# A change to a kernel

A Trainium2 kernel in Tile. Each change is traced through the code before it is run; then its result is given, and at the end why.

## The reference

~~~python
import numpy as np
import jax
import jax.numpy as jnp
def _softmax(x, axis=-1):
    return jax.nn.softmax(x, axis=axis)
def _gelu(x):
    return jax.nn.gelu(x, approximate=True)
def _silu(x):
    return jax.nn.silu(x)
def _sigmoid(x):
    return jax.nn.sigmoid(x)
def _layernorm(x, axis=-1, eps=1e-05):
    m = jnp.mean(x, axis=axis, keepdims=True)
    v = jnp.var(x, axis=axis, keepdims=True)
    return (x - m) / jnp.sqrt(v + eps)
def _scatter_add(tgt, idx, src, axis=0):
    return tgt.at[idx].add(src)
def _segment_sum(src, seg, n):
    return jax.ops.segment_sum(src, seg, n)
kernel_name = 'mk_seq_preln_d1_jaxref_r4_332231'
def setup_inputs(seed: int=0):
    np.random.seed(seed)
    _w = jnp.asarray
    def _L0_attn_setup():
        import jax, jax.numpy as jnp
        import numpy as np
        B, S, QD = (2, 1024, 512)
        H, D = (32, 64)
        INNER = H * D
        key = jax.random.key(seed)
        ks = jax.random.split(key, 6)
        scale = 1.0 / np.sqrt(QD)
        return {'hidden_states': jax.random.normal(ks[0], (B, S, QD), dtype=jnp.float32), 'Wq': jax.random.normal(ks[1], (QD, INNER), dtype=jnp.float32) * scale, 'Wk': jax.random.normal(ks[2], (QD, INNER), dtype=jnp.float32) * scale, 'Wv': jax.random.normal(ks[3], (QD, INNER), dtype=jnp.float32) * scale, 'Wo': jax.random.normal(ks[4], (INNER, QD), dtype=jnp.float32) * (1.0 / np.sqrt(INNER)), 'bo': jax.random.normal(ks[5], (QD,), dtype=jnp.float32) * 0.01}
    _L0_attn_in = _L0_attn_setup()
    def _L0_ffn_setup():
        import jax, jax.numpy as jnp
        import numpy as np
        E, TOP_K, D, H = (8, 2, 512, 352)
        B, S = (2, 512)
        key = jax.random.key(seed)
        ks = jax.random.split(key, 8)
        x = jax.random.normal(ks[0], (B, S, D), dtype=jnp.float32)
        gate_w = jax.random.normal(ks[1], (E, D), dtype=jnp.float32) * (1.0 / np.sqrt(D))
        gate_b = jax.random.normal(ks[2], (E,), dtype=jnp.float32) * 0.01
        bias = jnp.zeros((E,), dtype=jnp.float32)
        w1 = jax.random.normal(ks[3], (E, H, D), dtype=jnp.float32) * (1.0 / np.sqrt(D))
        b1 = jax.random.normal(ks[4], (E, H), dtype=jnp.float32) * 0.01
        w2 = jax.random.normal(ks[5], (E, D, H), dtype=jnp.float32) * (1.0 / np.sqrt(H))
        b2 = jax.random.normal(ks[6], (E, D), dtype=jnp.float32) * 0.01
        return {'x': x, 'gate_w': gate_w, 'gate_b': gate_b, 'bias': bias, 'w1': w1, 'b1': b1, 'w2': w2, 'b2': b2}
    _L0_ffn_in = _L0_ffn_setup()
    _d = {'L0_attn_hidden_states': _L0_attn_in['hidden_states'], 'L0_attn_Wq': _L0_attn_in['Wq'], 'L0_attn_Wk': _L0_attn_in['Wk'], 'L0_attn_Wv': _L0_attn_in['Wv'], 'L0_attn_Wo': _L0_attn_in['Wo'], 'L0_attn_bo': _L0_attn_in['bo'], 'L0_ffn_gate_w': _L0_ffn_in['gate_w'], 'L0_ffn_gate_b': _L0_ffn_in['gate_b'], 'L0_ffn_bias': _L0_ffn_in['bias'], 'L0_ffn_w1': _L0_ffn_in['w1'], 'L0_ffn_b1': _L0_ffn_in['b1'], 'L0_ffn_w2': _L0_ffn_in['w2'], 'L0_ffn_b2': _L0_ffn_in['b2']}
    _x0 = _d['L0_attn_hidden_states']
    _d['L0_attn_hidden_states'] = jax.random.normal(jax.random.fold_in(jax.random.key(seed), 1), (1, 2048, 512), dtype=_x0.dtype)
    del _x0
    return _d
def reference(L0_attn_hidden_states, L0_attn_Wq, L0_attn_Wk, L0_attn_Wv, L0_attn_Wo, L0_attn_bo, L0_ffn_gate_w, L0_ffn_gate_b, L0_ffn_bias, L0_ffn_w1, L0_ffn_b1, L0_ffn_w2, L0_ffn_b2):
    def _L0_attn_ref(hidden_states, Wq, Wk, Wv, Wo, bo):
        import jax, jax.numpy as jnp
        import numpy as np
        B, S, QD = (2, 1024, 512)
        H, D = (32, 64)
        INNER = H * D
        b, s, _ = hidden_states.shape
        def proj(W):
            return (hidden_states @ W).reshape(b, s, H, D).transpose(0, 2, 1, 3)
        q = jax.nn.relu(proj(Wq))
        k = jax.nn.relu(proj(Wk))
        v = proj(Wv)
        kv = jnp.einsum('bhsd,bhse->bhde', k, v)
        qkv = jnp.einsum('bhsd,bhde->bhse', q, kv)
        key_sum = k.sum(axis=2)
        normalizer = jnp.einsum('bhsd,bhd->bhs', q, key_sum)
        normalizer = jnp.clip(normalizer, 1e-06, None)[..., None]
        out = qkv / normalizer
        out = out.transpose(0, 2, 1, 3).reshape(b, s, INNER)
        return out @ Wo + bo
    def _L0_ffn_ref(x, gate_w, gate_b, bias, w1, b1, w2, b2):
        import jax, jax.numpy as jnp
        import numpy as np
        E, TOP_K, D, H = (8, 2, 512, 352)
        B, S = (2, 512)
        b, s, d = x.shape
        xf = x.reshape(-1, d)
        scores = xf @ gate_w.T + gate_b + bias
        top_scores, top_idx = jax.lax.top_k(scores, TOP_K)
        gates = jax.nn.softmax(top_scores, axis=-1)
        comb = jnp.sum(jax.nn.one_hot(top_idx, E, dtype=gates.dtype) * gates[..., None], axis=1)
        h = jax.nn.silu(jnp.einsum('td,ehd->teh', xf, w1) + b1)
        y = jnp.einsum('teh,edh->ted', h, w2) + b2
        out = jnp.einsum('ted,te->td', y, comb)
        return out.reshape(b, s, d)
    x = L0_attn_hidden_states
    x = x + _L0_attn_ref(_layernorm(x, axis=-1), L0_attn_Wq, L0_attn_Wk, L0_attn_Wv, L0_attn_Wo, L0_attn_bo)
    x = x + _L0_ffn_ref(_layernorm(x, axis=-1), L0_ffn_gate_w, L0_ffn_gate_b, L0_ffn_bias, L0_ffn_w1, L0_ffn_b1, L0_ffn_w2, L0_ffn_b2)
    return x
_drawn_inputs = setup_inputs
def setup_inputs(seed=0):
    import zlib
    import numpy as np
    out = dict(_drawn_inputs(seed))
    spreads = {'L0_ffn_bias': (0.0, 0.1)}
    factors = {'L0_ffn_b1': 8.0, 'L0_ffn_b2': 8.0}
    for name, (base, spread) in spreads.items():
        noise = np.random.default_rng([zlib.crc32(name.encode()), seed]).standard_normal(out[name].shape)
        drawn = base * np.exp(spread * noise) if base else spread * noise
        out[name] = jnp.asarray(drawn.astype(out[name].dtype))
    for name, factor in factors.items():
        out[name] = (out[name] * factor).astype(out[name].dtype)
    return out
~~~

## The kernel

This version passes the check below.

~~~python
from contextlib import ExitStack
import concourse.bass as bass
import concourse.tile as tile
from concourse import mybir
from concourse.bass import ds, ts
from concourse.masks import make_identity
from concourse._compat import with_exitstack
FP = mybir.dt.float32
FR = mybir.dt.float32r
BF = mybir.dt.bfloat16
I32 = mybir.dt.int32
U32 = mybir.dt.uint32
AF = mybir.ActivationFunctionType
ALU = mybir.AluOpType
AX = mybir.AxisListType
PSUM = bass.MemoryType.PSUM
DRAM = bass.MemoryType.DRAM
P = 128
N_TRASH = P
@with_exitstack
def linear_attention__then__moe_kernel(
    ctx: ExitStack,
    tc: tile.TileContext,
    x: bass.AP,
    wq: bass.AP,
    wk: bass.AP,
    wv: bass.AP,
    wo: bass.AP,
    bo: bass.AP,
    gate_w: bass.AP,
    gate_b: bass.AP,
    bias: bass.AP,
    w1: bass.AP,
    b1: bass.AP,
    w2: bass.AP,
    b2: bass.AP,
    out: bass.AP,
):
    nc = tc.nc
    S, C = x.shape
    INNER = wq.shape[1]
    E, HF = b1.shape
    D = 64
    CC = C // P
    NT = S // P
    TB = 512
    TT = TB // P
    NB = S // TB
    QW = 512
    NQ = INNER // QW
    PP = QW // P
    HQ = QW // D
    NH = -(-HF // P)
    HL = HF - (NH - 1) * P
    NTT = 2 * NT + E - 1
    J = NT
    EPS = 1e-5
    F1B = 3
    G1 = 8
    F1 = -(-(2 * G1 * P - E * (P - 1)) // P) // 2 * 2
    assert E * J == P
    const = ctx.enter_context(tc.tile_pool(name="const", bufs=1))
    fp1 = ctx.enter_context(tc.tile_pool(name="fp1", bufs=1))
    dram = ctx.enter_context(tc.tile_pool(name="dram", bufs=1, space=DRAM))
    ps = ctx.enter_context(tc.tile_pool(name="ps", bufs=2, space=PSUM))
    KB = 256
    W1N = E * CC * HF
    W2N = E * NH * C
    AREA = 2 * W1N + W2N
    area = const.tile([P, AREA], FR, name="area")
    def region(kb, n):
        return area[:, kb * KB : kb * KB + n]
    xT = [
        region(k0, 16 * KB).rearrange("p (l c s) -> p l c s", l=2, c=CC) for k0 in (0, 16, 32, 88)
    ]
    slot_s = [
        region(k0, 16 * KB).rearrange("p (c l n) -> p c l n", c=CC, l=2) for k0 in (48, 104)
    ]
    slot_n = [
        region(k0, 16 * KB).rearrange("p (c l n) -> p c l n", c=CC, l=2) for k0 in (64, 120)
    ]
    kvt = region(80, 4 * KB).rearrange("p (l a b) -> p l a b", l=2, a=PP)
    stage = region(84, 4 * KB).rearrange("p (l n) -> p l n", l=2)
    wos = [region(k0, 4 * KB).rearrange("p (l n) -> p l n", l=2) for k0 in (80, 84)]
    w1a = [
        area[:, l * W1N : (l + 1) * W1N].rearrange("p (e c h) -> p e c h", e=E, c=CC)
        for l in range(2)
    ]
    w1f = [area[:, l * W1N : (l + 1) * W1N] for l in range(2)]
    w2h = area[:, 2 * W1N :].rearrange("p (e k n) -> p e k n", e=E, k=NH)
    xnd = dram.tile([NT, P, 2, C], FR, name="xnd")
    kvd = dram.tile([NQ, P, 2, PP, P], FR, name="kvd")
    x1d = dram.tile([NT, P, C], FP, name="x1d")
    w1d = dram.tile([2, P, W1N], FR, name="w1d")
    xg_d = dram.tile([S, C + E], FP, name="xg_d")
    xg_1 = dram.tile([G1 * P, C + E], FP, name="xg_1")
    hd = dram.tile([F1, P, HF], FP, name="hd")
    def acc_bank(name):
        return ps.tile([P, 512], FP, tag="acc", bufs=4, name=name)
    def mm_bank(name):
        return ps.tile([P, 512], FP, tag="mm", bufs=2, name=name)
    def aux_bank(name):
        return ps.tile([P, 512], FP, tag="aux", bufs=2, name=name)
    def mm3(o, lhs, rhs, start, stop):
        (lh, ll), (rh, rl) = lhs, rhs
        nc.tensor.matmul(o, lh, rh, start=start, stop=False)
        nc.tensor.matmul(o, lh, rl, start=False, stop=False)
        nc.tensor.matmul(o, ll, rh, start=False, stop=stop)
    def split(hi, lo, src):
        nc.scalar.copy(hi, src)
        nc.vector.tensor_sub(lo, src, hi.bitcast(FP))
    def words(engine, o, i):
        engine.dma_start(o.bitcast(FP), i.bitcast(FP))
    ident = const.tile([P, P], FP, name="ident")
    make_identity(nc, ident)
    eps = const.tile([P, 1], FP, name="eps")
    nc.vector.memset(eps, EPS)
    nc.scalar.activation(const.tile([P, 1], FP, tag="sd", bufs=2, name="sd"), eps, AF.Sqrt)
    rc = ctx.enter_context(tc.tile_pool(name="rc", bufs=1))
    frp = ctx.enter_context(tc.tile_pool(name="frp", bufs=1))
    attn = ExitStack()
    fpb = attn.enter_context(tc.tile_pool(name="fpb", bufs=1))
    frw = attn.enter_context(tc.tile_pool(name="frw", bufs=1))
    xs = {}
    def load_x(t):
        xs[t] = fpb.tile([P, C], FP, tag="x", bufs=3, name="xt")
        nc.sync.dma_start(xs[t], x[ts(t, P), :])
    raws = {}
    def raw_load(key, src):
        raws[key] = fpb.tile([P, 512], FP, tag="raw", bufs=4, name="raw")
        nc.sync.dma_start(raws[key], src)
    def raw_split(key, hi, lo):
        split(hi, lo, raws.pop(key))
    load_x(0)
    for c in range(CC):
        raw_load(("k", 0, c), wk[ts(c, P), ts(0, QW)])
    load_x(1)
    def norm(xt, dst, on_act=False):
        st = const.tile([P, 6], FP, tag="st", bufs=2, name="st")
        nc.vector.bn_stats(st, xt)
        mv = const.tile([P, 2], FP, tag="mv", bufs=2, name="mv")
        nc.vector.bn_aggr(mv, st)
        sd = const.tile([P, 1], FP, tag="sd", bufs=2, name="sd")
        nc.scalar.activation(sd, mv[:, 1:2], AF.Sqrt, bias=eps)
        rs = const.tile([P, 1], FP, tag="rs", bufs=2, name="rs")
        nc.vector.reciprocal(rs, sd)
        if on_act:
            mr = const.tile([P, 1], FP, tag="mr", bufs=2, name="mr")
            nc.vector.tensor_scalar(mr, mv[:, 0:1], rs, -1.0, ALU.mult, ALU.mult)
            nc.scalar.activation(dst, xt, AF.Identity, bias=mr, scale=rs)
        else:
            nc.vector.tensor_scalar(dst, xt, mv[:, 0:1], rs, ALU.subtract, ALU.mult)
    def transpose4(src, name):
        tp = aux_bank(name)
        tp3 = tp.rearrange("p (c s) -> p c s", c=4)
        for c in range(4):
            nc.tensor.transpose(tp3[:, c, :], src[:, ts(c, P)], ident)
        return tp3
    xns, gacc, kts, kacc = {}, {}, {}, {}
    def a_norm(t):
        xn = fpb.tile([P, C], FP, tag="xn", bufs=3, name="xn")
        norm(xs.pop(t), xn)
        xns[t] = frw.tile([P, 2, C], FR, tag="xs", bufs=3, name="xn_hl")
        split(xns[t][:, 0, :], xns[t][:, 1, :], xn)
        words(nc.sync, xnd[t], xns[t])
        tp3 = transpose4(xn, "xtp")
        b, tt = divmod(t, TT)
        split(xT[b][:, 0, :, ts(tt, P)], xT[b][:, 1, :, ts(tt, P)], tp3)
    def a_xn(s):
        xns[s] = frw.tile([P, 2, C], FR, tag="xs", bufs=3, name="xn_hl")
        words(nc.sync, xns[s], xnd[s % NT])
    def xt_parts(t, c):
        b, tt = divmod(t, TT)
        return xT[b][:, 0, c, ts(tt, P)], xT[b][:, 1, c, ts(tt, P)]
    def parts(slot, c):
        return slot[:, c, 0, :], slot[:, c, 1, :]
    def a_k(s):
        j, t = divmod(s, NT)
        pk = mm_bank("pk")
        for c in range(CC):
            mm3(pk, xt_parts(t, c), parts(slot_s[j % 2], c), c == 0, c == CC - 1)
        k = frp.tile([P, 2, QW], FR, tag="kk", bufs=2, name="k")
        nc.scalar.activation(k[:, 0, :], pk, AF.Relu)
        nc.vector.scalar_tensor_tensor(
            k[:, 1, :], pk, 0.0, k[:, 0, :].bitcast(FP), ALU.max, ALU.subtract
        )
        kts[s] = k
        if t == 0:
            kacc[j] = fpb.tile([P, QW], FP, tag="kacc", bufs=2, name="kacc")
            nc.vector.tensor_scalar_max(kacc[j], pk, 0.0)
        else:
            nc.vector.scalar_tensor_tensor(kacc[j], pk, 0.0, kacc[j], ALU.max, ALU.add)
    def a_g(s):
        j, t = divmod(s, NT)
        if t == 0:
            gacc[j] = [acc_bank(f"g{c}") for c in range(CC)]
        k, xn = kts.pop(s), xns.pop(s)
        for c in range(CC):
            mm3(
                gacc[j][c], (xn[:, 0, ts(c, P)], xn[:, 1, ts(c, P)]), (k[:, 0, :], k[:, 1, :]),
                t == 0, t == NT - 1,
            )
        if t == NT - 1:
            for c in range(CC):
                split(slot_n[1][:, c, 0, :], slot_n[1][:, c, 1, :], gacc[j][c])
    ksb = {}
    def a_kv(j):
        pkv = aux_bank("pkv").rearrange("p (a b) -> p a b", a=PP)
        for p in range(PP):
            for c in range(CC):
                w, g = slot_n[0][:, c], slot_n[1][:, c]
                mm3(
                    pkv[:, p, :], (w[:, 0, ts(p, P)], w[:, 1, ts(p, P)]),
                    (g[:, 0, ts(p, P)], g[:, 1, ts(p, P)]), c == 0, c == CC - 1,
                )
        for r in range(0, P, D):
            o = slice(r, r + D)
            split(kvt[o, 0, :, o], kvt[o, 1, :, o], pkv[o, :, o])
        words(nc.sync, kvd[j], kvt)
        pks = aux_bank("pks")
        nc.tensor.matmul(pks, ones, kacc[j], start=True, stop=True)
        ksb[j] = fpb.tile([P, QW], FP, tag="ksb", bufs=NQ, name="ksb")
        nc.scalar.copy(ksb[j], pks)
    qs, qTs, x1s, xn2s, x2Ts, ms = {}, {}, {}, {}, {}, {}
    def b_x1(s):
        j, t = divmod(s, NT)
        x1s[s] = fpb.tile([P, C], FP, tag="x1", bufs=4, name="x1")
        if j == 0:
            nc.sync.dma_start(x1s[s], x[ts(t, P), :])
            nc.gpsimd.tensor_add(x1s[s], x1s[s], bo_b)
        else:
            nc.sync.dma_start(x1s[s], x1d[t])
    def b_q(s):
        j, t = divmod(s, NT)
        pq = mm_bank("pq")
        for c in range(CC):
            mm3(pq, xt_parts(t, c), parts(slot_s[j % 2], c), c == 0, c == CC - 1)
        q = fpb.tile([P, QW], FP, tag="x", bufs=3, name="q")
        nc.scalar.activation(q, pq, AF.Relu)
        qs[s] = q
    def b_n(s):
        j, t = divmod(s, NT)
        q = qs[s]
        q3 = q.rearrange("p (h d) -> p h d", h=HQ)
        qk = fpb.tile([P, QW], FP, tag="kacc", bufs=2, name="qk")
        (nc.gpsimd if j == NQ - 1 else nc.vector).tensor_mul(qk, q, ksb[j])
        n = rc.tile([P, HQ, 1], FP, tag="n", bufs=2, name="n")
        nc.vector.tensor_reduce(n, qk.rearrange("p (h d) -> p h d", h=HQ), AX.X, ALU.add)
        nc.vector.tensor_scalar_max(n, n, 1e-6)
        nc.vector.reciprocal(n, n)
        qn = fpb.tile([P, QW], FP, tag="xn", bufs=3, name="qn")
        nc.vector.tensor_tensor(
            qn.rearrange("p (h d) -> p h d", h=HQ), q3, n.to_broadcast([P, HQ, D]), ALU.mult
        )
        qs[s] = qn
    def b_t(s):
        tp3 = transpose4(qs.pop(s), "qtp")
        qT = frw.tile([P, 2, PP, P], FR, tag="xs", bufs=3, name="qT")
        split(qT[:, 0], qT[:, 1], tp3)
        qTs[s] = qT
    def b_m(j, p):
        if p == 0:
            ms[j] = frp.tile([P, 2, PP, P], FR, tag="kk", bufs=2, name="kv_sb")
            words(nc.sync, ms[j], kvd[j])
        kv, w = ms[j], wos[p % 2]
        raw_split(("o", j, p), w[:, 0, :], w[:, 1, :])
        pm = aux_bank("pm")
        mm3(pm, (kv[:, 0, p, :], kv[:, 1, p, :]), (w[:, 0, :], w[:, 1, :]), True, True)
        m = slot_n[j % 2][:, p]
        split(m[:, 0, :], m[:, 1, :], pm)
    def b_o(s):
        j, t = divmod(s, NT)
        po = acc_bank("po")
        qT = qTs.pop(s)
        for p in range(PP):
            mm3(po, (qT[:, 0, p, :], qT[:, 1, p, :]), parts(slot_n[j % 2], p), p == 0, p == PP - 1)
        x1 = x1s[s]
        nc.vector.tensor_add(x1, x1, po)
        if j < NQ - 1:
            nc.sync.dma_start(x1d[t], x1s.pop(s))
        else:
            nc.sync.dma_start(out[ts(t, P), :], x1)
            xn2 = fp1.tile([P, C], FP, tag="f1", bufs=F1B, name="xn2")
            norm(x1s.pop(s), xn2, on_act=True)
            nc.sync.dma_start(xg_d[ts(t, P), 0:C], xn2)
            if t < G1:
                nc.sync.dma_start(xg_1[ts(t, P), 0:C], xn2)
            xn2s[t] = xn2
    def b_t2(t):
        tp3 = transpose4(xn2s.pop(t), "x2tp")
        x2T = frp.tile([P, CC, P], FP, tag="kk", bufs=2, name="x2T")
        nc.scalar.copy(x2T, tp3)
        x2Ts[t] = x2T
    route, mks = {}, {}
    def b_s(t):
        x2T = x2Ts.pop(t)
        pg = acc_bank("pg")
        for c in range(CC):
            nc.tensor.matmul(pg[:, 0:E], x2T[:, c, :], gw[:, c, :], start=c == 0, stop=c == CC - 1)
        sc = rc.tile([P, E], FP, tag="sc", bufs=2, name="sc")
        nc.vector.tensor_add(sc, pg[:, 0:E], gsum)
        top = rc.tile([P, 8], FP, tag="top", bufs=2, name="top")
        nc.vector.max(top, sc)
        at = rc.tile([P, 8], U32, tag="at", bufs=2, name="at")
        nc.vector.max_index(at, top, sc)
        ef = rc.tile([P, 2, 1], FP, tag="ef", bufs=3, name="ef")
        nc.vector.tensor_copy(ef[:, :, 0], at[:, 0:2])
        mk = rc.tile([P, 2, E], BF, tag="mk", bufs=TT + 2, name="mk")
        nc.vector.tensor_tensor(
            mk, iota8.to_broadcast([P, 2, E]), ef.to_broadcast([P, 2, E]), ALU.is_equal
        )
        nc.vector.tensor_sub(dif[:, t : t + 1], top[:, 0:1], top[:, 1:2])
        m = rc.tile([P, E], BF, tag="m", bufs=2, name="m")
        nc.vector.tensor_add(m, mk[:, 0, :], mk[:, 1, :])
        route[t], mks[t] = (ef, m), mk
    def b_r(t):
        ef, m = route[t]
        mk = mks[t]
        pr = acc_bank("pr")
        nc.tensor.matmul(pr[:, 0:E], upper, m, start=True, stop=False)
        nc.tensor.matmul(pr[:, 0:E], ones_bf, macc, start=False, stop=True)
        nc.vector.tensor_add(macc, macc, m)
        mr = rc.tile([P, 2, E], FP, tag="mr", bufs=2, name="mr")
        nc.vector.tensor_tensor(
            mr, mk, pr[:, 0:E].rearrange("p (a e) -> p a e", a=1).to_broadcast([P, 2, E]), ALU.mult
        )
        rk = rc.tile([P, 2, 1], FP, tag="rk", bufs=2, name="rk")
        nc.vector.tensor_reduce(rk, mr, AX.X, ALU.add)
        jf = rc.tile([P, 2, 1], FP, tag="jf", bufs=2, name="jf")
        nc.vector.tensor_scalar(jf, rk, 1.0 / P, -(P - 1) / (2.0 * P), ALU.mult, ALU.add)
        nc.vector.tensor_scalar(jf, jf, 12582912.0, 12582912.0, ALU.add, ALU.subtract)
        pos = rc.tile([P, 2, 1], FP, tag="pos", bufs=2, name="pos")
        nc.vector.scalar_tensor_tensor(pos, jf, -float(P), rk, ALU.mult, ALU.add)
        ej = rc.tile([P, 2, 1], FP, tag="ej", bufs=2, name="ej")
        nc.vector.scalar_tensor_tensor(ej, ef, float(J), jf, ALU.mult, ALU.add)
        oh = frp.tile([P, 2, 2, P], FR, tag="hT", bufs=2, name="oh")
        for n in range(2):
            nc.gpsimd.tensor_scalar(oh[:, n, 0, :], iota, ej[:, n, :], None, ALU.is_equal)
            nc.gpsimd.tensor_scalar(
                oh[:, n, 1, :], iota, pos[:, n, :], tok1[:, t : t + 1], ALU.is_equal, ALU.mult
            )
        route[t] = oh
    tabs = {}
    ptab = {}
    def b_tab(t):
        g, first, last = (0, 0, G1 - 1) if t < G1 else (1, G1, NT - 1)
        if t == first:
            ptab[g] = acc_bank("ptab")
        oh = route.pop(t)
        for n in range(2):
            nc.tensor.matmul(
                ptab[g][:, 0:P], oh[:, n, 0, :], oh[:, n, 1, :],
                start=(t == first and n == 0), stop=(t == last and n == 1),
            )
        if t == last:
            tabs[g] = rc.tile([P, P], FR, name=f"tab{g}")
            nc.scalar.copy(tabs[g], ptab.pop(g)[:, 0:P])
    def b_gates(b):
        g = rc.tile([P, 2, TT], FP, tag="g", bufs=2, name="g")
        for n in range(2):
            nc.scalar.activation(g[:, n, :], dif[:, ts(b, TT)], AF.Sigmoid, scale=1.0 - 2.0 * n)
        for tt in range(TT):
            t = b * TT + tt
            mk = mks[t]
            cb = rc.tile([P, E], FP, tag="cb", bufs=2, name="cb")
            nc.vector.tensor_scalar(cb, mk[:, 0, :], g[:, 0, tt : tt + 1], None, ALU.mult)
            nc.vector.scalar_tensor_tensor(
                cb, mk[:, 1, :], g[:, 1, tt : tt + 1], cb, ALU.mult, ALU.add
            )
            nc.sync.dma_start(xg_d[ts(t, P), C : C + E], cb)
            if t < G1:
                nc.sync.dma_start(xg_1[ts(t, P), C : C + E], cb)
    ones = fpb.tile([P, P], FP, name="ones")
    nc.gpsimd.memset(ones, 1.0)
    ones_bf = rc.tile([P, P], BF, name="ones_bf")
    nc.gpsimd.memset(ones_bf, 1.0)
    upper = rc.tile([P, P], BF, name="upper")
    nc.gpsimd.affine_select(
        out=upper, in_=ones_bf, compare_op=ALU.is_gt, fill=0.0, base=0, pattern=[[1, P]],
        channel_multiplier=-1,
    )
    def temp():
        return fp1.tile([P, C + E], FP, tag="f1", bufs=F1B, name="temp")
    def iota_fp(name, shape, pattern, base, mult, dt=FP):
        ti = temp()[:, 0 : shape[1]].bitcast(I32)
        nc.gpsimd.iota(ti, pattern=pattern, base=base, channel_multiplier=mult)
        tf = rc.tile(shape, dt, name=name)
        nc.gpsimd.tensor_copy(tf, ti)
        return tf
    iota = iota_fp("iota", [P, P], [[1, P]], 0, 0, BF)
    iota8 = iota[:, 0:E].rearrange("p (a e) -> p a e", a=1)
    tok1 = iota_fp("tok1", [P, NT], [[P, NT]], 1, 1)
    part = iota_fp("part", [P, 1], [[0, 1]], 0, 1)
    e_of = rc.tile([P, 1], FP, name="e_of")
    nc.vector.tensor_scalar(e_of, part, 1.0 / J, -(J - 1) / (2.0 * J), ALU.mult, ALU.add)
    nc.vector.tensor_scalar(e_of, e_of, 12582912.0, 12582912.0, ALU.add, ALU.subtract)
    j_of = rc.tile([P, 1], FP, name="j_of")
    nc.vector.scalar_tensor_tensor(j_of, e_of, -float(J), part, ALU.mult, ALU.add)
    j128 = rc.tile([P, 1], FP, name="j128")
    nc.vector.tensor_scalar_mul(j128, j_of, float(P))
    j128f = rc.tile([P, 1], FP, name="j128f")
    nc.vector.tensor_scalar_add(j128f, j128, float(P - 1))
    trow = rc.tile([P, 1], FP, name="trow")
    nc.vector.tensor_scalar_add(trow, part, float(S + 1))
    j01 = const.tile([P, 2], FP, name="j01")
    for n in range(2):
        nc.vector.tensor_scalar(j01[:, n : n + 1], j_of, float(n), None, ALU.is_equal)
    e_bf = rc.tile([P, 1], BF, name="e_bf")
    nc.vector.tensor_copy(e_bf, e_of)
    same = rc.tile([P, E], FP, name="same")
    nc.vector.tensor_scalar(same, iota[:, 0:E], e_of, None, ALU.is_equal)
    pick = rc.tile([P, E, J], BF, name="pick")
    nc.vector.memset(pick, 0.0)
    nc.vector.tensor_copy(
        pick[:, :, 0:2], same.rearrange("p (e a) -> p e a", a=1).to_broadcast([P, E, 2])
    )
    macc = rc.tile([P, E], BF, name="macc")
    nc.vector.memset(macc, 0.0)
    dif = rc.tile([P, NT], FP, name="dif")
    gb = temp()[:, 0 : 2 * E].rearrange("p (l e) -> p l e", l=2)
    nc.gpsimd.dma_start(gb[:, 0, :], gate_b.partition_broadcast(P))
    nc.gpsimd.dma_start(gb[:, 1, :], bias.partition_broadcast(P))
    gsum = const.tile([P, E], FP, name="gsum")
    nc.gpsimd.tensor_add(gsum, gb[:, 0, :], gb[:, 1, :])
    gw = rc.tile([P, CC, E], FP, name="gw")
    nc.gpsimd.dma_start(gw, gate_w.rearrange("(c p) e -> p c e", p=P))
    bo_b = fpb.tile([P, C], FP, name="bo_b")
    nc.gpsimd.dma_start(bo_b, bo.partition_broadcast(P))
    b1m = const.tile([P, HF], FR, name="b1m")
    b1r = temp()[:, 0:HF]
    for e in range(E):
        nc.gpsimd.dma_start(b1r[e * J : (e + 1) * J, :], b1[e].partition_broadcast(J))
    b1h = temp()[:, 0:HF]
    nc.gpsimd.tensor_copy(b1m, b1r)
    nc.gpsimd.tensor_copy(b1h, b1m.bitcast(FP))
    nc.gpsimd.tensor_sub(b1r, b1r, b1h)
    nc.gpsimd.tensor_scalar(b1h, b1h, j01[:, 0:1], None, ALU.mult)
    nc.gpsimd.tensor_scalar(b1r, b1r, j01[:, 1:2], None, ALU.mult)
    nc.gpsimd.tensor_add(b1m, b1h, b1r)
    nc.gpsimd.memset(area[:, 80 * KB : 84 * KB].bitcast(FP), 0.0)
    trash = temp()[:, 0:C]
    nc.gpsimd.memset(trash, 0.0)
    nc.gpsimd.dma_start(out[S : S + N_TRASH, :], trash)
    for c in range(CC):
        raw_split(("k", 0, c), slot_s[0][:, c, 0, :], slot_s[0][:, c, 1, :])
    a_norm(0)
    n_w1 = W1N // 512
    for s in range(NQ * NT):
        j, t = divmod(s, NT)
        if j == 0:
            if t + 2 < NT:
                load_x(t + 2)
            if t + 1 < NT:
                a_norm(t + 1)
        if s + 1 >= NT and s + 1 < NQ * NT:
            a_xn(s + 1)
        if t == 8 and j + 1 < NQ:
            for c in range(CC):
                raw_load(("k", j + 1, c), wk[ts(c, P), ts(j + 1, QW)])
        if t in (9, 10, 11, 12) and j + 1 < NQ:
            c = t - 9
            w = slot_s[(j + 1) % 2]
            raw_split(("k", j + 1, c), w[:, c, 0, :], w[:, c, 1, :])
        if t == 9 and j == NQ - 1:
            for c in range(CC):
                raw_load(("q", 0, c), wq[ts(c, P), ts(0, QW)])
        if t in (10, 11, 12, 13) and j == NQ - 1:
            c = t - 10
            raw_split(("q", 0, c), slot_s[0][:, c, 0, :], slot_s[0][:, c, 1, :])
        if t == 12:
            for c in range(CC):
                raw_load(("v", j, c), wv[ts(c, P), ts(j, QW)])
        if t in (13, 14):
            for c in (2 * t - 26, 2 * t - 25):
                raw_split(("v", j, c), slot_n[0][:, c, 0, :], slot_n[0][:, c, 1, :])
        w = s - NT
        if 0 <= w < n_w1:
            if w == 0:
                raw_load(("w1", 0), w1[:, ts(0, 512)])
            raw_split(("w1", w), stage[:, 0, :], stage[:, 1, :])
            for l in range(2):
                words(nc.sync, w1d[l][:, ts(w, 512)], stage[:, l, :])
            if w + 1 < n_w1:
                raw_load(("w1", w + 1), w1[:, ts(w + 1, 512)])
        a_k(s)
        if s:
            a_g(s - 1)
        if j and t == 2:
            a_kv(j - 1)
    b_x1(0)
    b_x1(1)
    a_g(NQ * NT - 1)
    def load_o(j, p):
        raw_load(("o", j, p), wo[j * QW + p * P : j * QW + (p + 1) * P, :])
    def load_w1(l, e):
        n = CC * HF
        words(nc.gpsimd, w1f[l][:, e * n : (e + 1) * n], w1d[l][:, e * n : (e + 1) * n])
    def tail(s):
        t2 = s - (NQ - 1) * NT
        for lag, f in ((3, b_t2), (4, b_s), (5, b_r), (6, b_tab)):
            if 0 <= t2 - lag < NT:
                f(t2 - lag)
                if f is b_s and (t2 - lag) % TT == TT - 1:
                    b_gates((t2 - lag) // TT)
    NI = NTT + NTT % 2
    idx = const.tile([P, 2, NI], I32, name="idx")
    eid = const.tile([1, NI], I32, name="eid")
    sel2 = const.tile([P, NI, 1], FR, name="sel2")
    emask = const.tile([P, NI, E], BF, name="emask")
    taken = rc.tile([P, 1], FP, name="taken")
    def assign(g):
        i0, i1 = ((0, F1), (F1, NI))[g]
        n = i1 - i0
        wide = rc.tile([P, E, J], BF, tag="wide", bufs=1, name="wide")
        nc.vector.tensor_copy(
            wide, macc.rearrange("p (e a) -> p e a", a=1).to_broadcast([P, E, J])
        )
        pn = acc_bank("pn")
        nc.tensor.matmul(
            pn[:, 0:1], wide.rearrange("p e j -> p (e j)"), ones_bf[:, 0:1], start=True, stop=True
        )
        used = rc.tile([P, 1], FP, tag="used", bufs=2, name="used")
        if g == 0:
            nc.vector.tensor_tensor(used, pn[:, 0:1], j128f, ALU.is_gt)
        else:
            nc.vector.tensor_tensor(used, pn[:, 0:1], j128, ALU.is_gt)
            nc.vector.tensor_sub(used, used, taken)
        pi = acc_bank("pi")
        used_bf = rc.tile([P, 1], BF, tag="used_bf", bufs=2, name="used_bf")
        nc.vector.tensor_copy(used_bf, used)
        nc.tensor.matmul(pi[:, 0:1], upper, used_bf, start=True, stop=True)
        nth = rc.tile([P, 1], FP, tag="nth", bufs=2, name="nth")
        nc.vector.tensor_copy(nth, pi[:, 0:1])
        sel = rc.tile([P, NI], FR, tag="sel", bufs=1, name="sel")[:, 0:n]
        nc.vector.tensor_scalar(sel, iota[:, 0:n], nth, used, ALU.is_equal, ALU.mult)
        sel_bf = rc.tile([P, NI], BF, tag="sel_bf", bufs=1, name="sel_bf")[:, 0:n]
        nc.vector.tensor_scalar(sel_bf, iota[:, 0:n], nth, used, ALU.is_equal, ALU.mult)
        if g == 0:
            nc.vector.tensor_scalar(taken, nth, float(F1), used, ALU.is_lt, ALU.mult)
        pt = acc_bank("pt")
        for k in range(g + 1):
            nc.tensor.matmul(pt[:, 0:n], tabs[k], sel, start=k == 0, stop=k == g)
        nc.vector.tensor_scalar(idx[:, 0, i0:i1], pt[:, 0:n], 1.0, 0.0, ALU.subtract, ALU.max)
        pad = rc.tile([P, NI], FP, tag="pad", bufs=1, name="pad")[:, 0:n]
        nc.vector.tensor_scalar(pad, pt[:, 0:n], 0.0, trow, ALU.is_equal, ALU.mult)
        nc.vector.scalar_tensor_tensor(
            idx[:, 1, i0:i1], pt[:, 0:n], -1.0, pad, ALU.add, ALU.add
        )
        pe = acc_bank("pe")
        nc.tensor.matmul(pe[0:1, 0:n], e_bf, sel_bf, start=True, stop=True)
        nc.vector.tensor_copy(eid[:, i0:i1], pe[0:1, 0:n])
        po2 = mm_bank("po2")
        nc.tensor.matmul(
            po2[:, 0:n], pick.rearrange("p e j -> p (e j)"), sel_bf, start=True, stop=True
        )
        nc.scalar.copy(sel2[:, i0:i1, 0], po2[:, 0:n])
        sele = rc.tile([P, NI, E], BF, tag="sele", bufs=1, name="sele")[:, 0:n]
        nc.vector.tensor_tensor(
            sele, sel_bf.rearrange("p (i a) -> p i a", a=1).to_broadcast([P, n, E]),
            same.rearrange("p (a e) -> p a e", a=1).to_broadcast([P, n, E]), ALU.mult,
        )
        pm = mm_bank("pm")
        nc.tensor.matmul(
            pm[:, 0 : n * E], ones_bf, sele.rearrange("p i e -> p (i e)"), start=True, stop=True
        )
        nc.scalar.copy(emask[:, i0:i1].rearrange("p i e -> p (i e)"), pm[:, 0 : n * E])
    NS = NQ * NT
    for s in range(NS + 2):
        j, t = divmod(s, NT)
        if s + 2 < NS:
            b_x1(s + 2)
        if s < NS:
            b_q(s)
            b_n(s)
        if s == 0:
            for p in range(PP):
                load_o(0, p)
        if s == 1:
            a_kv(NQ - 1)
            for p in range(PP):
                b_m(0, p)
        if 2 <= s < NS + 2:
            b_o(s - 2)
        if 1 <= s < NS + 1:
            b_t(s - 1)
        if j < NQ - 1:
            if t == 4:
                for c in range(CC):
                    raw_load(("q", j + 1, c), wq[ts(c, P), ts(j + 1, QW)])
            if t in (5, 6, 7, 8):
                c = t - 5
                w = slot_s[(j + 1) % 2]
                raw_split(("q", j + 1, c), w[:, c, 0, :], w[:, c, 1, :])
            if t == 9:
                for p in range(PP):
                    load_o(j + 1, p)
            if t in (10, 11, 12, 13):
                b_m(j + 1, t - 10)
        tail(s)
        if s == (NQ - 1) * NT + G1 - 1 + 6:
            assign(0)
        for l, e, t0 in (
            (0, 0, 5), (0, 1, 5), (1, 1, 6), (1, 2, 6), (1, 3, 7), (1, 4, 7), (1, 5, 8), (1, 6, 8),
            (1, 7, 9), (0, 2, 9), (0, 3, 10), (0, 4, 10), (0, 5, 13), (0, 6, 13), (0, 7, 14), (1, 0, 14),
        ):
            if s == (NQ - 1) * NT + t0:
                load_w1(l, e)
    attn.close()
    cw = ctx.enter_context(tc.tile_pool(name="cw", bufs=1, reuse_waits="tile"))
    w2l = cw.tile([P, E, NH, C], FR, name="w2l")
    raw2 = {}
    def load_w2(e, k):
        n = P if k < NH - 1 else HL
        raw2[e, k] = cw.tile([P, C], FP, tag="y", bufs=2, name="raw2")
        nc.sync.dma_start(raw2[e, k][:n, :], w2[e, k * P : k * P + n, :])
        if k == NH - 1:
            nc.sync.dma_start(raw2[e, k][n : n + 1, :], b2[e : e + 1, :])
    def split_w2(e, k):
        n = P if k < NH - 1 else HL + 1
        split(w2h[:n, e, k, :], w2l[:n, e, k, :], raw2.pop((e, k))[:n, :])
    pieces = [(e, k) for e in range(E) for k in range(NH)]
    def prep_w2(n):
        for i in range(n):
            if pieces:
                load_w2(*pieces[0])
                split_w2(*pieces.pop(0))
    HB = 2
    hbuf = cw.tile([P, HB, NH * P], FP, name="hbuf")
    nc.vector.memset(hbuf[:, :, HF:], 0.0)
    nc.vector.memset(hbuf[:, :, HF : HF + 1], 1.0)
    gates = const.tile([P, NI], FP, name="gates")
    xgs, xgTs, hTs, hslot = {}, {}, {}, {}
    n_h = 0
    def c_e(i):
        return ds(
            nc.values_load(
                eid[0:1, i : i + 1], engines=[mybir.EngineType.PE], min_val=0, max_val=E - 1,
                skip_runtime_bounds_check_because="it is the number of one of the E experts, or 0",
            ),
            1,
        )
    def c_x(i):
        xg = fp1.tile([P, C + E], FP, tag="f1", bufs=F1B, name="xg")
        rows = xg_1 if i < F1 else xg_d
        nc.gpsimd.indirect_dma_start(
            xg, None, rows[:, :], bass.IndirectOffsetOnAxis(idx[:, 0, i : i + 1].bitcast(U32), 0)
        )
        xgs[i] = xg
    def c_t(i):
        xg = xgs.pop(i)
        tp3 = transpose4(xg, "xgtp")
        xgT = frp.tile([P, 2, CC, P], FR, tag="kk", bufs=2, name="xgT")
        split(xgT[:, 0], xgT[:, 1], tp3)
        xgTs[i] = xgT
        ge = const.tile([P, E], FP, tag="ge", bufs=2, name="ge")
        nc.vector.tensor_mul(ge, xg[:, C : C + E], emask[:, i, :])
        nc.vector.tensor_reduce(gates[:, i : i + 1], ge, AX.X, ALU.add)
    def h_slot(i):
        nonlocal n_h
        hslot[i] = hbuf[:, n_h % HB, :]
        n_h += 1
        return hslot[i]
    def c_h(i):
        e = c_e(i)
        xgT = xgTs.pop(i)
        ph = mm_bank("ph")
        for c in range(CC):
            mm3(
                ph[:, 0:HF], (xgT[:, 0, c, :], xgT[:, 1, c, :]), (w1a[0][:, e, c, :], w1a[1][:, e, c, :]),
                c == 0, False,
            )
        nc.tensor.matmul(
            ph[:, 0:HF], sel2[:, i, :].to_broadcast([P, P]), b1m, start=False, stop=True
        )
        nc.scalar.activation(h_slot(i)[:, 0:HF], ph[:, 0:HF], AF.Silu)
    def h_out(i):
        nc.sync.dma_start(hd[i], hslot.pop(i)[:, 0:HF])
    def h_in(i):
        nc.sync.dma_start(h_slot(i)[:, 0:HF], hd[i])
    def c_ht(i):
        h = hslot.pop(i)
        tp = aux_bank("htp").rearrange("p (k s) -> p k s", k=4)
        for k in range(NH):
            nc.tensor.transpose(tp[:, k, :], h[:, ts(k, P)], ident)
        hT = frp.tile([P, 2, NH, P], FR, tag="hT", bufs=2, name="hT")
        split(hT[:, 0], hT[:, 1], tp[:, 0:NH, :])
        hTs[i] = hT
    def c_y(i):
        e = c_e(i)
        hT = hTs.pop(i)
        py = acc_bank("py")
        for k in range(NH):
            n = P if k < NH - 1 else HL + 1
            mm3(
                py, (hT[:n, 0, k, :], hT[:n, 1, k, :]), (w2h[:n, e, k, :], w2l[:n, e, k, :]),
                k == 0, k == NH - 1,
            )
        ys = cw.tile([P, C], FP, tag="y", bufs=2, name="ys")
        nc.vector.tensor_scalar(ys, py, gates[:, i : i + 1], None, ALU.mult)
        nc.gpsimd.indirect_dma_start(
            out[:, :], bass.IndirectOffsetOnAxis(idx[:, 1, i : i + 1].bitcast(U32), 0), ys, None,
            compute_op=ALU.add,
        )
    c_x(0)
    c_x(1)
    c_t(0)
    for i in range(F1):
        if i % 2 == 0 and NS + 2 + i // 2 < NS + 6:
            tail(NS + 2 + i // 2)
        if i == F1 - 1:
            assign(1)
        c_h(i)
        h_out(i)
        if i + 1 < F1:
            c_t(i + 1)
        if i + 2 < F1:
            c_x(i + 2)
        prep_w2(3)
    prep_w2(len(pieces))
    lead = 3
    for i in range(lead):
        h_in(i)
        c_ht(i)
        if i == 0:
            c_x(F1)
            c_x(F1 + 1)
        c_y(i)
    c_t(F1)
    late = lead
    for i in range(F1, NTT + 1):
        if i < NTT:
            c_h(i)
        if i + 1 < NTT:
            c_t(i + 1)
        if i + 2 < NTT:
            c_x(i + 2)
        if i > F1:
            c_y(i - 1)
        if i % 2 == 0 and late < F1:
            h_in(late)
            c_ht(late)
            c_y(late)
            late += 1
        if i < NTT:
            c_ht(i)
_SHAPE = (1, 2048, 512)
def kernel(**inputs):
    import numpy as np
    import concourse.bacc as bacc
    from concourse.bass_utils import run_bass_kernel_spmd
    a = {n: np.asarray(v) for n, v in inputs.items()}
    x = a["L0_attn_hidden_states"]
    w1 = a["L0_ffn_w1"]
    e, h, d = w1.shape
    given = {
        "x": x.reshape(x.shape[0] * x.shape[1], x.shape[2]),
        "wq": a["L0_attn_Wq"],
        "wk": a["L0_attn_Wk"],
        "wv": a["L0_attn_Wv"],
        "wo": a["L0_attn_Wo"],
        "bo": a["L0_attn_bo"],
        "gate_w": a["L0_ffn_gate_w"].T,
        "gate_b": a["L0_ffn_gate_b"],
        "bias": a["L0_ffn_bias"],
        "w1": w1.reshape(e, h, d // P, P).transpose(3, 0, 2, 1).reshape(P, -1),
        "b1": a["L0_ffn_b1"],
        "w2": a["L0_ffn_w2"].transpose(0, 2, 1),
        "b2": a["L0_ffn_b2"],
    }
    nc = bacc.Bacc(
        "TRN2", target_bir_lowering=False, num_devices=1, dynamic_dma_scratch_size=2048
    )
    arrays, args = {}, []
    for name, v in given.items():
        v = np.ascontiguousarray(v)
        arrays[f"in_{name}"] = v
        args.append(
            nc.dram_tensor(f"in_{name}", v.shape, mybir.dt.from_np(v.dtype), kind="ExternalInput").ap()
        )
    rows = _SHAPE[1] + N_TRASH
    args.append(nc.dram_tensor("out_0", (rows, _SHAPE[2]), FP, kind="ExternalOutput").ap())
    with tile.TileContext(nc) as tc:
        linear_attention__then__moe_kernel(tc, *args)
    r = run_bass_kernel_spmd(nc, [arrays], core_ids=[0])
    return r.results[0]["out_0"][: _SHAPE[1]].reshape(_SHAPE)
~~~

## The check

Each version is built for the chip and then run in the instruction-level simulator with its race detector on. The run must end, and the outputs must be finite and agree with the reference within bounds. A version can fail by a data race, a semaphore race, a deadlock, NaN or inf, wrong values, a read of memory that it has not written, or a refusal by the build. The simulator fills memory that was never written with NaN and refuses most reads of bytes that still belong to an earlier tile. Tile gives a tile its slot at its first write; tiles of one tag take their slots in the order in which the code first writes them, while other ready work may be reordered; a deadlock over slots is found when the kernel is built. The race detector takes semaphore waits and drains, with what follows from them, as order. Queue order serves between TensorE's matmuls and transposes, except in the row-tile case below; on another engine it does not order a compute instruction's write after an earlier compute instruction's read, whatever the distance. It also counts as data races, when nothing orders them, two engines on one PSUM bank and 32-partition quadrant, reads included; two matmuls from different row tiles of one tiling mode into one bank and quadrant; and two Pool instructions in which different Q7 cores both read or both write the same 16 partitions, the cores being counted from each operand's start partition. A wait on an engine's compute instruction covers its earlier compute instructions. Most reads of SBUF or PSUM bytes last written under another tensor's name are refused, padding included.

## Change 1, to the kernel above

~~~diff
--- before.py
+++ after.py
@@ -1,4 +1,5 @@
 from contextlib import ExitStack
+from itertools import chain, repeat
 import concourse.bass as bass
 import concourse.tile as tile
 from concourse import mybir
@@ -135,7 +136,7 @@
     for c in range(CC):
         raw_load(("k", 0, c), wk[ts(c, P), ts(0, QW)])
     load_x(1)
-    def norm(xt, dst, on_act=False):
+    def norm(xt, dst):
         st = const.tile([P, 6], FP, tag="st", bufs=2, name="st")
         nc.vector.bn_stats(st, xt)
         mv = const.tile([P, 2], FP, tag="mv", bufs=2, name="mv")
@@ -144,12 +145,19 @@
         nc.scalar.activation(sd, mv[:, 1:2], AF.Sqrt, bias=eps)
         rs = const.tile([P, 1], FP, tag="rs", bufs=2, name="rs")
         nc.vector.reciprocal(rs, sd)
-        if on_act:
-            mr = const.tile([P, 1], FP, tag="mr", bufs=2, name="mr")
-            nc.vector.tensor_scalar(mr, mv[:, 0:1], rs, -1.0, ALU.mult, ALU.mult)
-            nc.scalar.activation(dst, xt, AF.Identity, bias=mr, scale=rs)
-        else:
-            nc.vector.tensor_scalar(dst, xt, mv[:, 0:1], rs, ALU.subtract, ALU.mult)
+        nc.vector.tensor_scalar(dst, xt, mv[:, 0:1], rs, ALU.subtract, ALU.mult)
+    def norm_act(xt, total, dst):
+        nm = const.tile([P, 1], FP, tag="nm", bufs=2, name="nm")
+        nc.vector.tensor_scalar_mul(nm, total, -1.0 / C)
+        ss = const.tile([P, 1], FP, tag="ss", bufs=2, name="ss")
+        nc.scalar.activation(dst, xt, AF.Square, bias=nm, accum_out=ss)
+        sd = const.tile([P, 1], FP, tag="sd", bufs=2, name="sd")
+        nc.scalar.activation(sd, ss, AF.Sqrt, bias=eps, scale=1.0 / C)
+        rs = const.tile([P, 1], FP, tag="rs", bufs=2, name="rs")
+        nc.vector.reciprocal(rs, sd)
+        nr = const.tile([P, 1], FP, tag="nr", bufs=2, name="nr")
+        nc.vector.tensor_mul(nr, nm, rs)
+        nc.scalar.activation(dst, xt, AF.Identity, bias=nr, scale=rs)
     def transpose4(src, name):
         tp = aux_bank(name)
         tp3 = tp.rearrange("p (c s) -> p c s", c=4)
@@ -243,7 +251,7 @@
         q = qs[s]
         q3 = q.rearrange("p (h d) -> p h d", h=HQ)
         qk = fpb.tile([P, QW], FP, tag="kacc", bufs=2, name="qk")
-        (nc.gpsimd if j == NQ - 1 else nc.vector).tensor_mul(qk, q, ksb[j])
+        nc.vector.tensor_mul(qk, q, ksb[j])
         n = rc.tile([P, HQ, 1], FP, tag="n", bufs=2, name="n")
         nc.vector.tensor_reduce(n, qk.rearrange("p (h d) -> p h d", h=HQ), AX.X, ALU.add)
         nc.vector.tensor_scalar_max(n, n, 1e-6)
@@ -274,14 +282,16 @@
         qT = qTs.pop(s)
         for p in range(PP):
             mm3(po, (qT[:, 0, p, :], qT[:, 1, p, :]), parts(slot_n[j % 2], p), p == 0, p == PP - 1)
-        x1 = x1s[s]
-        nc.vector.tensor_add(x1, x1, po)
+        x1 = x1s.pop(s)
         if j < NQ - 1:
-            nc.sync.dma_start(x1d[t], x1s.pop(s))
+            nc.vector.tensor_add(x1, x1, po)
+            nc.sync.dma_start(x1d[t], x1)
         else:
+            total = const.tile([P, 1], FP, tag="total", bufs=2, name="total")
+            nc.vector.scalar_tensor_tensor(x1, po, 1.0, x1, ALU.mult, ALU.add, accum_out=total)
             nc.sync.dma_start(out[ts(t, P), :], x1)
             xn2 = fp1.tile([P, C], FP, tag="f1", bufs=F1B, name="xn2")
-            norm(x1s.pop(s), xn2, on_act=True)
+            norm_act(x1, total, xn2)
             nc.sync.dma_start(xg_d[ts(t, P), 0:C], xn2)
             if t < G1:
                 nc.sync.dma_start(xg_1[ts(t, P), 0:C], xn2)
@@ -305,7 +315,7 @@
         nc.vector.max_index(at, top, sc)
         ef = rc.tile([P, 2, 1], FP, tag="ef", bufs=3, name="ef")
         nc.vector.tensor_copy(ef[:, :, 0], at[:, 0:2])
-        mk = rc.tile([P, 2, E], BF, tag="mk", bufs=TT + 2, name="mk")
+        mk = rc.tile([P, 2, E], BF, tag="mk", bufs=NT - G1 + 4, name="mk")
         nc.vector.tensor_tensor(
             mk, iota8.to_broadcast([P, 2, E]), ef.to_broadcast([P, 2, E]), ALU.is_equal
         )
@@ -335,8 +345,8 @@
         nc.vector.scalar_tensor_tensor(ej, ef, float(J), jf, ALU.mult, ALU.add)
         oh = frp.tile([P, 2, 2, P], FR, tag="hT", bufs=2, name="oh")
         for n in range(2):
-            nc.gpsimd.tensor_scalar(oh[:, n, 0, :], iota, ej[:, n, :], None, ALU.is_equal)
-            nc.gpsimd.tensor_scalar(
+            nc.vector.tensor_scalar(oh[:, n, 0, :], iota, ej[:, n, :], None, ALU.is_equal)
+            nc.vector.tensor_scalar(
                 oh[:, n, 1, :], iota, pos[:, n, :], tok1[:, t : t + 1], ALU.is_equal, ALU.mult
             )
         route[t] = oh
@@ -355,21 +365,26 @@
         if t == last:
             tabs[g] = rc.tile([P, P], FR, name=f"tab{g}")
             nc.scalar.copy(tabs[g], ptab.pop(g)[:, 0:P])
-    def b_gates(b):
-        g = rc.tile([P, 2, TT], FP, tag="g", bufs=2, name="g")
+    def b_gates(last):
+        t0 = 0 if last < G1 else G1
+        n_t = last + 1 - t0
+        g = rc.tile([P, 2, NT - G1], FP, tag="g", bufs=1, name="g")
         for n in range(2):
-            nc.scalar.activation(g[:, n, :], dif[:, ts(b, TT)], AF.Sigmoid, scale=1.0 - 2.0 * n)
-        for tt in range(TT):
-            t = b * TT + tt
-            mk = mks[t]
-            cb = rc.tile([P, E], FP, tag="cb", bufs=2, name="cb")
-            nc.vector.tensor_scalar(cb, mk[:, 0, :], g[:, 0, tt : tt + 1], None, ALU.mult)
+            nc.scalar.activation(
+                g[:, n, 0:n_t], dif[:, t0 : last + 1], AF.Sigmoid, scale=1.0 - 2.0 * n
+            )
+        cb = rc.tile([P, NT - G1, E], FP, tag="cb", bufs=1, name="cb")
+        for t in range(t0, last + 1):
+            mk, i = mks[t], t - t0
+            nc.vector.tensor_scalar(cb[:, i], mk[:, 0, :], g[:, 0, i : i + 1], None, ALU.mult)
             nc.vector.scalar_tensor_tensor(
-                cb, mk[:, 1, :], g[:, 1, tt : tt + 1], cb, ALU.mult, ALU.add
+                cb[:, i], mk[:, 1, :], g[:, 1, i : i + 1], cb[:, i], ALU.mult, ALU.add
             )
-            nc.sync.dma_start(xg_d[ts(t, P), C : C + E], cb)
-            if t < G1:
-                nc.sync.dma_start(xg_1[ts(t, P), C : C + E], cb)
+        for rows in (xg_d, xg_1) if last < G1 else (xg_d,):
+            nc.sync.dma_start(
+                rows[t0 * P : (last + 1) * P, C : C + E].rearrange("(t p) e -> p t e", p=P),
+                cb[:, 0:n_t],
+            )
     ones = fpb.tile([P, P], FP, name="ones")
     nc.gpsimd.memset(ones, 1.0)
     ones_bf = rc.tile([P, P], BF, name="ones_bf")
@@ -500,8 +515,8 @@
         for lag, f in ((3, b_t2), (4, b_s), (5, b_r), (6, b_tab)):
             if 0 <= t2 - lag < NT:
                 f(t2 - lag)
-                if f is b_s and (t2 - lag) % TT == TT - 1:
-                    b_gates((t2 - lag) // TT)
+                if f is b_s and t2 - lag in (G1 - 1, NT - 1):
+                    b_gates(t2 - lag)
     NI = NTT + NTT % 2
     idx = const.tile([P, 2, NI], I32, name="idx")
     eid = const.tile([1, NI], I32, name="eid")
@@ -525,6 +540,7 @@
         else:
             nc.vector.tensor_tensor(used, pn[:, 0:1], j128, ALU.is_gt)
             nc.vector.tensor_sub(used, used, taken)
+        yield
         pi = acc_bank("pi")
         used_bf = rc.tile([P, 1], BF, tag="used_bf", bufs=2, name="used_bf")
         nc.vector.tensor_copy(used_bf, used)
@@ -537,6 +553,7 @@
         nc.vector.tensor_scalar(sel_bf, iota[:, 0:n], nth, used, ALU.is_equal, ALU.mult)
         if g == 0:
             nc.vector.tensor_scalar(taken, nth, float(F1), used, ALU.is_lt, ALU.mult)
+        yield
         pt = acc_bank("pt")
         for k in range(g + 1):
             nc.tensor.matmul(pt[:, 0:n], tabs[k], sel, start=k == 0, stop=k == g)
@@ -559,12 +576,14 @@
             sele, sel_bf.rearrange("p (i a) -> p i a", a=1).to_broadcast([P, n, E]),
             same.rearrange("p (a e) -> p a e", a=1).to_broadcast([P, n, E]), ALU.mult,
         )
+        yield
         pm = mm_bank("pm")
         nc.tensor.matmul(
             pm[:, 0 : n * E], ones_bf, sele.rearrange("p i e -> p (i e)"), start=True, stop=True
         )
         nc.scalar.copy(emask[:, i0:i1].rearrange("p i e -> p (i e)"), pm[:, 0 : n * E])
     NS = NQ * NT
+    steps = chain(assign(0), assign(1), repeat(None))
     for s in range(NS + 2):
         j, t = divmod(s, NT)
         if s + 2 < NS:
@@ -597,8 +616,8 @@
             if t in (10, 11, 12, 13):
                 b_m(j + 1, t - 10)
         tail(s)
-        if s == (NQ - 1) * NT + G1 - 1 + 6:
-            assign(0)
+        if s >= (NQ - 1) * NT + G1 - 1 + 6:
+            next(steps)
         for l, e, t0 in (
             (0, 0, 5), (0, 1, 5), (1, 1, 6), (1, 2, 6), (1, 3, 7), (1, 4, 7), (1, 5, 8), (1, 6, 8),
             (1, 7, 9), (0, 2, 9), (0, 3, 10), (0, 4, 10), (0, 5, 13), (0, 6, 13), (0, 7, 14), (1, 0, 14),
@@ -707,8 +726,8 @@
     for i in range(F1):
         if i % 2 == 0 and NS + 2 + i // 2 < NS + 6:
             tail(NS + 2 + i // 2)
-        if i == F1 - 1:
-            assign(1)
+        if i >= F1 - 1:
+            next(steps)
         c_h(i)
         h_out(i)
         if i + 1 < F1:
@@ -721,10 +740,11 @@
     for i in range(lead):
         h_in(i)
         c_ht(i)
-        if i == 0:
+        c_y(i)
+        next(steps)
+        if i == lead - 2:
             c_x(F1)
             c_x(F1 + 1)
-        c_y(i)
     c_t(F1)
     late = lead
     for i in range(F1, NTT + 1):
@@ -779,7 +799,7 @@
         )
     rows = _SHAPE[1] + N_TRASH
     args.append(nc.dram_tensor("out_0", (rows, _SHAPE[2]), FP, kind="ExternalOutput").ap())
-    with tile.TileContext(nc) as tc:
+    with tile.TileContext(nc, schedule_with_timeline_sim=True) as tc:
         linear_attention__then__moe_kernel(tc, *args)
     r = run_bass_kernel_spmd(nc, [arrays], core_ids=[0])
     return r.results[0]["out_0"][: _SHAPE[1]].reshape(_SHAPE)
~~~

### Trace

1. The hunks, in order.
- Import of `chain, repeat`.
- `norm` loses `on_act`. `norm_act` is new, with [P,1] const tags `nm`, `ss`, `nr` and the shared `sd`, `rs`.
- `b_n`: the `qk` multiply is always on VectorE.
- `b_o`: x1 is popped early. The last j uses `scalar_tensor_tensor` with `accum_out=total`.
- `mk` bufs goes from 6 to 12.
- `oh` is built on VectorE.
- `b_gates(last)` takes eight tiles at a time, with `g` and `cb` at bufs=1 and one strided DMA per destination. `tail` calls it at t = 7 and 15.
- `assign` gains three `yield`s. `steps = chain(assign(0), assign(1), repeat(None))` is advanced in the s loop, in the F1 loop and in the lead loop.
- `c_x(F1)` and `c_x(F1+1)` move to lead trip 1.
- `TileContext` takes `schedule_with_timeline_sim=True`.

2. `norm_act`. `nm = -total/C`. Square with bias `nm` gives (x-mean)^2, and its sum goes into `ss`. Sqrt of ss/C + eps gives the deviation. `nr = -mean*rs`, and Identity with scale `rs` and bias `nr` gives (x-mean)*rs. The first activation leaves squares in `dst`; are they ever read? The second overwrites all C columns before the DMA and `b_t2` in traced order. The Trainium skill gives ACTIVATE an accumulator output and [P,1] pointer scale and bias, so the operands are legal.

3. `b_o`. `po` is PSUM and `x1` is SBUF, so only one tensor input comes from PSUM. The result is po*1 + x1, with its row sum in `total`, which has two slots and one reader. In the j<3 branch x1 is popped before its add, but the local name keeps the tile. Sound.

4. `oh` and `qk` on VectorE. All operands are in SBUF and start at partition 0. The arithmetic is unchanged.

5. `mk` lifetime. `b_gates(7)` runs after `b_s(7)` and reads mks 0..7. `b_r(7)` follows later. `b_gates(15)` reads 8..15. The thirteenth allocation, t=12, reuses the slot of t=0, whose readers `b_r(0)` and `b_gates(7)` are already traced. t=15 reuses t=3. Twelve slots are enough.

6. `b_gates`. For last=7: t0=0, n_t=8, `dif[:, 0:8]`. For last=15: t0=8, `dif[:, 8:16]`. `cb` is [P,8,8] and all of it is written in both calls. The destination rows t0*128..(last+1)*128 rearranged "(t p) e -> p t e" match [128,8,8], with partitions in dim 0 on the SBUF side. The second `cb` waits for the first group's DMAs, which depend on nothing later. No slot cycle. Growth is a few hundred bytes.

7. The generator, counted. C=512, INNER=2048, QW=512, so NQ=4. S=2048, so NT=16. NS=64 and the loop runs s=0..65. The condition `s >= (NQ-1)*NT + G1-1+6` is s >= 48+13 = 61, so `next(steps)` is called at s = 61, 62, 63, 64, 65: five calls.
`assign` has three yields, hence four segments: (1) count and `used`; (2) `pi`, `sel`, `sel_bf`, `taken`; (3) `pt`, `idx`, `eid`, `sel2`, `sele`; (4) `emask`.

8. Where does the fourth call stop? s=61, 62 and 63 end at the three yields of `assign(0)`. At s=64 segment 4 runs and the generator returns without a yield. `chain` then moves to `assign(1)` within that same `next`, and it runs to its first yield. So segment 1 of `assign(1)` is traced at s=64, and segment 2 at s=65.

9. What is in `macc` at s=64? Segment 1 copies `macc` into `wide` and forms `used = (pn > j128) - taken`. `macc` is filled by `nc.vector.tensor_add(macc, macc, m)` in `b_r(t)`, at lag 5. `tail(64)` has t2=16 and so runs `b_r(11)`. Tiles 12..15 are added at s=65..68, that is in `tail(65)` and then `tail(66)`, `tail(67)`, `tail(68)` inside the F1 loop. Tile follows traced order through the dependency on `macc`: the copy into `wide` sees tiles 0..11 only, and the later adds wait behind it. Scheduling cannot change that.
In the old code `assign(1)` ran at i = F1-1, after `tail(69)`. F1: (2048-1016)=1032, ceil(1032/128)=9, then 9//2*2 = 8. The tails at i=0,2,4,6 are s=66..69, so `macc` was full at i=7.

10. Does a later segment recount? Segment 2 at s=65 takes `used` as it stands, casts it, ranks it with `upper`, and fills `sel` and `sel_bf`. At i=7 segment 3 multiplies `tabs[1]` by that `sel`. `tabs[1]` is written in `b_tab(15)` at tail 69, so it is complete and no KeyError arises; the selection is the stale one. The first lead call runs segment 4, and the others give None.

11. Size of the loss. Twelve tiles carry 2*1536 = 3072 assignments against 4096 in total. Summed over e, the count at selection is 3072. An expert with 384 at that point has blocks j=0..2 marked. At its final count of about 512 it needs j=3, and j=4 if above 512. Could rounding up hide this? The marked blocks hold at most 3072 + 8*127 = 4088 rows, fewer than 4096 assignments. So at least eight routed rows are dropped whatever the routing, and near-even loads drop many more, about one block per expert. Those rows get no expert output added to `out`, leaving x1 alone. The gate-weighted expert output, with b2 scaled by 8, is not negligible there.

12. Do the unselected positions fail sooner in another way? With `sel` zero, pt=0, so the gather index is max(-1,0)=0 and the scatter row is -1 + part + 2049 = 2048+part, inside the 2176 rows. `eid` is 0, in range. Everything stays finite and in bounds.

13. Slots in the split `assign`. `wide`, `sel`, `sel_bf`, `pad` and `sele` have one buffer each. Group 1's `wide` comes after group 0's matmul, and its `sel` at s=65 after group 0's segment 3 at s=63. In `acc`, `ptab[1]` is held from s=62 while pn, pi, pt, pe, po, pg and pr share three slots, each evacuated at once. No cycle appears. `idx` and `emask` for F1 are written before `c_x(F1)` and `c_t(F1)`.

14. Weighing. The norm, gates, slots and engine moves hold. The fault certain on every schedule is the fourth `next`, which enters `assign(1)` with four tiles still absent from `macc`. The run is expected to end with finite outputs that lack many expert contributions. The effect of `schedule_with_timeline_sim` is not printed, and it does not alter traced dependencies. The forecast is wrong values.

Verdict before the run: it gives wrong values (chance of passing: 4 in 100).

### Result

The version gave wrong values.

~~~text
output 0 (1, 2048, 512): relative error 1.463e-01 (under 2e-2 is asked for); farthest at (0, 2044, 429): 0.8538429737091064 for -1.5169341564178467
~~~

## Trying a fix

Step 8 found it, with steps 9 to 11: the fourth `next(steps)` enters `assign(1)` on an incomplete `macc`. Row 2044 lies in tile 15, one of the four tiles absent; 0.854 against -1.517 and relative error 0.1463 fit dropped expert rows.

~~~diff
--- before.py
+++ after.py
@@ -584,5 +584,5 @@
         nc.scalar.copy(emask[:, i0:i1].rearrange("p i e -> p (i e)"), pm[:, 0 : n * E])
     NS = NQ * NT
-    steps = chain(assign(0), assign(1), repeat(None))
+    steps = chain(assign(0), repeat(None, 2), assign(1), repeat(None))
     for s in range(NS + 2):
         j, t = divmod(s, NT)
~~~

The calls at s=64 and 65 now take the two idle items, so `assign(1)` starts at i=7, after `tail(69)`, with `macc` and `tabs[1]` complete. Its third segment falls in lead trip 1, before `c_x(F1)`, and its last in trip 2, before `c_t(F1)`. The new risk is the later interleaving with `c_y` over `acc` and `mm` banks, or a race under the changed schedule; every bank is evacuated promptly, so a pass is likely. Chance of passing: 92 in 100.

The patched version passed the check.

The run confirms that starting `assign(1)` after `tail(69)` is enough; the patched version was not run on a chip. The patch cures the fault and keeps the split. Only the call at s = 65 does no work: the call at s = 64 still runs the last segment of `assign(0)` before it takes the first idle item. It depends on the counts of calls and `yield`s. Another place to mend is `assign(0)`: at s = 61 it counts `macc` after `b_r(8)`, while `tabs[0]` holds tiles 0 to 7. The pass does not prove that sound.

## Why change 1 failed

A generator's code is traced when `next` reaches it, and `chain` moves on in the same call when one generator returns without a `yield`. Tile keeps the traced order of the accesses to `macc`, so it cannot move a copy behind later adds. In the passing kernel `assign(1)` stood at `i == F1 - 1`, after `tail(69)`. A chip would execute the same early count and give wrong rows too (not run).

The trace in hindsight. The forecast of wrong values was right, and steps 8 and 9 decided it. Recounted: five calls in the s loop, F1 = 8, `b_r(11)` at s = 64, bound 3072 + 1016 = 4088. One sentence of step 11 is too strong: what is dropped is one (token, expert) assignment, so a row keeps x1 alone only if both of its assignments are dropped. The result bears out step 11's judgement of the size: 1.463e-01 against 2e-2. One point was not traced: group 0's count at s = 61 already includes tile 8, in the passing kernel and in the patched version too. A block that only tile 8 fills, if it is among the first F1 blocks marked, would be taken with rows missing from `tabs[0]`. No run showed such a loss.

To carry over. When a function is cut into a generator and chained with the next, count the `next` calls against the yields, note that the call which ends one generator starts the next, and compare that moment with the updates that each accumulator it reads must hold by then, no fewer and no more.
